# A change to a kernel

A Trainium2 kernel in raw Bass. Each change is traced through the code before it is run; then its result is given, and at the end why.

## The inputs

From the reference program:

~~~python
kernel_name = 'mk_prb_d1_jaxref_r4_dbcecd'
_drawn_inputs = setup_inputs
def setup_inputs(seed: int=0):
    np.random.seed(seed)
    _w = jnp.asarray
    def _L0_attn_setup():
        import jax, jax.numpy as jnp
        import numpy as np
        B, L, D_IN, D_OUT, H, WIN = (1, 512, 256, 256, 16, 64)
        D_H = D_OUT // H
        key = jax.random.key(seed)
        ks = jax.random.split(key, 5)
        s = 0.02
        return {'x': jax.random.normal(ks[0], (B, L, D_IN), dtype=jnp.float32), 'Wq': jax.random.normal(ks[1], (D_IN, D_OUT), dtype=jnp.float32) * s, 'Wk': jax.random.normal(ks[2], (D_IN, D_OUT), dtype=jnp.float32) * s, 'Wv': jax.random.normal(ks[3], (D_IN, D_OUT), dtype=jnp.float32) * s, 'Wo': jax.random.normal(ks[4], (D_OUT, D_IN), dtype=jnp.float32) * s}
    _L0_attn_in = _L0_attn_setup()
    def _L0_ffn_setup():
        import jax, jax.numpy as jnp
        import numpy as np
        EPS = 1e-06
        LN_EPS = 1e-05
        def _absmean_core(W):
            gamma = jnp.mean(jnp.abs(W)) + EPS
            Ws = W / gamma
            Wq = jnp.sign(Ws) * jnp.minimum(jnp.round(jnp.abs(Ws)), 1.0)
            return (Wq, gamma)
        @jax.custom_vjp
        def absmean(W):
            return _absmean_core(W)[0]
        def _absmean_fwd(W):
            Wq, gamma = _absmean_core(W)
            return (Wq, gamma)
        def _absmean_bwd(gamma, g):
            return (g / gamma,)
        absmean.defvjp(_absmean_fwd, _absmean_bwd)
        def layernorm(x, w, b, eps=LN_EPS):
            mu = jnp.mean(x, axis=-1, keepdims=True)
            var = jnp.mean((x - mu) ** 2, axis=-1, keepdims=True)
            return (x - mu) * jax.lax.rsqrt(var + eps) * w + b
        key = jax.random.key(seed)
        k1, k2, k3 = jax.random.split(key, 3)
        d, h = (256, 1024)
        B, T = (8, 512)
        return {'x': jax.random.normal(k1, (B, T, d), jnp.float32), 'W_fc': jax.random.normal(k2, (h, d), jnp.float32), 'ln_w': jnp.ones((h,), jnp.float32), 'ln_b': jnp.zeros((h,), jnp.float32), 'W_proj': jax.random.normal(k3, (d, h), jnp.float32)}
    _L0_ffn_in = _L0_ffn_setup()
    _d = {'L0_attn_x': _L0_attn_in['x'], 'L0_attn_Wq': _L0_attn_in['Wq'], 'L0_attn_Wk': _L0_attn_in['Wk'], 'L0_attn_Wv': _L0_attn_in['Wv'], 'L0_attn_Wo': _L0_attn_in['Wo'], 'L0_ffn_W_fc': _L0_ffn_in['W_fc'], 'L0_ffn_ln_w': _L0_ffn_in['ln_w'], 'L0_ffn_ln_b': _L0_ffn_in['ln_b'], 'L0_ffn_W_proj': _L0_ffn_in['W_proj']}
    _x0 = _d['L0_attn_x']
    _d['L0_attn_x'] = jax.random.normal(jax.random.fold_in(jax.random.key(seed), 1), (8, 512, 256), dtype=_x0.dtype)
    del _x0
    return _d
def setup_inputs(seed=0):
    import zlib
    import numpy as np
    out = dict(_drawn_inputs(seed))
    spreads = {'L0_ffn_ln_w': (1.0, 0.2), 'L0_ffn_ln_b': (0.0, 0.1)}
    factors = {'L0_attn_Wq': 8.0, 'L0_attn_Wk': 8.0, 'L0_attn_Wv': 8.0, 'L0_attn_Wo': 8.0}
    for name, (base, spread) in spreads.items():
        noise = np.random.default_rng([zlib.crc32(name.encode()), seed]).standard_normal(out[name].shape)
        drawn = base * np.exp(spread * noise) if base else spread * noise
        out[name] = jnp.asarray(drawn.astype(out[name].dtype))
    for name, factor in factors.items():
        out[name] = (out[name] * factor).astype(out[name].dtype)
    return out
~~~

## The kernel

This version passes the check below. Parts that the changes do not touch are left out, as marked.

~~~python
import concourse.bass as bass
from concourse import mybir
from contextlib import ExitStack
def attention_and_ternary_ffn(
    nc: bass.Bass,
    x: bass.AP,
    w_q: bass.AP,
    w_k: bass.AP,
    w_v: bass.AP,
    w_o: bass.AP,
    w_fc: bass.AP,
    ln_w: bass.AP,
    ln_b: bass.AP,
    w_proj: bass.AP,
    out: bass.AP,
):
    fp32 = mybir.dt.float32
    fp16 = mybir.dt.float16
    bf16 = mybir.dt.bfloat16
    u32 = mybir.dt.uint32
    ALU = mybir.AluOpType
    ACT = mybir.ActivationFunctionType
    AX = mybir.AxisListType
    P = 128
    NB, L, D = x.shape
    HID = w_fc.shape[1]
    H = 16
    DH = D // H
    W = 64
    NT = L // P
    KD = D // P
    NH = HID // P
    NF = NH // 2
    NJ = L // W
    NP = H // 2
    HALF = NJ // 2
    VC = 2 * DH + 1
    LN_EPS = 1e-5
    EPS = 1e-6
    NEG = -1e38
    SMALLEST = 2.0 ** -100
    ctx = ExitStack()
    with ctx:
        def sb(name, shape, dt):
            return ctx.enter_context(nc.sbuf_tensor(name, shape, dt))
        def sem(name):
            return ctx.enter_context(nc.semaphore(name))
# ... lines 48 to 54 left out
        lnw_s = sb("lnw_s", [P, NH], fp32)
# ... lines 56 to 85 left out
        gel = sb("gel", [P, NF, 2, L], fp32)
# ... lines 87 to 90 left out
        g_hi = sb("g_hi", [P, NH, L], fp16)
        g_lo = sb("g_lo", [P, NH, L], fp16)
        negmax = sb("negmax", [P, NJ, NP], fp32)
        mt = sb("mt", [4 * NP, 2, 3, P], bf16)
        mt_left = sb("mt_left", [4 * NP, 2, 2, P], fp32)
        shift = sb("shift", [P, NJ, NP * P], bf16)
        PB = 3
# ... lines 98 to 108 left out
        moments = sb("moments", [P, NT, 2], fp32)
        msq = sb("msq", [P, NT], fp32)
        var2 = sb("var2", [P, NT], fp32)
# ... lines 112 to 117 left out
        scratch = nc.dram_tensor("qk_scratch", [2, 2, D, L], fp16, kind="Internal").ap()
        big = [ctx.enter_context(nc.psum_tensor(f"big{i}", [P, 2, 512], fp32)) for i in range(3)]
        small = [ctx.enter_context(nc.psum_tensor(f"small{i}", [P, 512], fp32)) for i in range(2)]
        PER = {}
        def event(name, per, unit=1, ahead=0):
            PER[name] = (sem(name), per * unit, unit, per * unit if ahead else 0)
            return name
# ... lines 125 to 137 left out
        proj_done = event("proj_done", NT)
        st_done = event("st_done", NJ)
        pv_done = event("pv_done", NJ)
        ct_done = event("ct_done", 2)
        wo_done = event("wo_done", NT)
        xt_hi_ready = event("xt_hi_ready", 1)
        qk_hi_ready = event("qk_hi_ready", 2)
        v_hi_ready = event("v_hi_ready", 1)
        gelu_ready = event("gelu_ready", NF)
        square_ready = event("square_ready", NF)
        exp_ready = event("exp_ready", NJ)
        p_hi_ready = event("p_hi_ready", NJ, ahead=1)
        ct_hi_ready = event("ct_hi_ready", 2)
        xn_ready = event("xn_ready", 1)
# ... lines 152 to 154 left out
        v_ready = event("v_ready", 1)
        g_hi_ready = event("g_hi_ready", NH)
        g_ready = event("g_ready", NH)
        max_ready = event("max_ready", NJ, ahead=1)
        mt_ready = event("mt_ready", 2, ahead=1)
        halves_ready = event("halves_ready", 1)
        moments_ready = event("moments_ready", 1, ahead=1)
        var_ready = event("var_ready", 1)
        proj_added = event("proj_added", NT, ahead=1)
        ffn_ready = event("ffn_ready", NT)
        rden_ready = event("rden_ready", NJ)
        ctx_ready = event("ctx_ready", NJ, ahead=1)
        ct_ready = event("ct_ready", 2, ahead=1)
        y_ready = event("y_ready", NT, ahead=1)
        ln_step = event("ln_step", 2)
        back_step = event("back_step", 9)
        res_ready = event("res_ready", 1)
        rstd_ready = event("rstd_ready", 1)
        rstd2_ready = event("rstd2_ready", 1)
        SUMS = 2 * (NF - 1)
        sum_ready = event("sum_ready", SUMS)
        ON_POOL = (2, 5)
        p_lo_pool = event("p_lo_pool", len(ON_POOL))
        p_lo_dve = event("p_lo_dve", NJ - len(ON_POOL))
        w_loaded = sem("w_loaded")
        fc_loaded = sem("fc_loaded")
        ln_loaded = sem("ln_loaded")
        pool_const = sem("pool_const")
        consts_ready = sem("consts_ready")
        dve_pre = sem("dve_pre")
        red_ready = sem("red_ready")
# ... lines 186 to 188 left out
        csum_done = sem("csum_done")
        weights_ready = sem("weights_ready")
        proj_t_ready = sem("proj_t_ready")
        csum_ready = sem("csum_ready")
        def count(b, name, n):
            _, per, unit, start = PER[name]
            return b * per + (n * unit + start)
        def wait(eng, b, name, n):
            eng.wait_ge(PER[name][0], count(b, name, n))
        def sig(name):
            return PER[name][0], PER[name][2]
        def start_ahead(eng, *names):
            for name in names:
                eng.sem_inc(PER[name][0], PER[name][3])
        FRONT = [("xt", 0), ("qk", 0), ("qk", 1), ("v", 0), ("fc", 0), ("fc", 1), ("fc", 2), ("fc", 3)]
        BOTH = [("sa", 0), ("sa", 1), ("sa", 2), ("mom", 0), ("sa", 3), ("xt", 0), ("sa", 4), ("mt", 0),
                ("proj", 0), ("sa", 5), ("sa", 6), ("proj", 1), ("sa", 7), ("qk", 0), ("mt", 1), ("st", 0),
                ("st", 1), ("proj", 2), ("st", 2), ("pv", 0), ("st", 3), ("pv", 1), ("qk", 1), ("st", 4),
                ("pv", 2), ("st", 5), ("pv", 3), ("proj", 3), ("st", 6), ("pv", 4), ("ct", 0), ("st", 7),
                ("pv", 5), ("pv", 6), ("pv", 7), ("v", 0), ("fc", 0), ("fc", 1), ("ct", 1), ("fc", 2),
                ("wo", 0), ("wo", 1), ("fc", 3), ("wo", 2), ("wo", 3)]
        BACK = [j for j in BOTH if j not in FRONT]
        READ_OUT = {"xt": xt_ready, "qk": qk_ready, "v": v_ready, "fc": gelu_ready, "sa": max_ready,
                    "mt": mt_ready, "mom": moments_ready, "proj": proj_added, "st": p_hi_ready,
                    "pv": ctx_ready, "ct": ct_ready, "wo": y_ready}
        IN_BIG = ("xt", "qk", "v", "fc", "sa", "st")
        slot = {}
        for ring, is_big in ((big, True), (small, False)):
            for i, j in enumerate([j for j in BOTH if (j[0] in IN_BIG) == is_big]):
                slot[j] = ring[i % len(ring)]
        def wait_slot(eng, b, order, i):
# ... lines 220 to 224 left out
            elif order is not FRONT:
                backs = [j for j in BOTH if slot[j] is mine and j not in FRONT]
                fronts = [j for j in BOTH if slot[j] is mine and j in FRONT]
                kind, n = backs[-1]
                assert PER[READ_OUT[kind]][3]
# ... lines 230 to 235 left out
        def _(sp):
            def load_x(b):
                sp.dma_start(x_in[:], x[b].rearrange("(t p) d -> p t d", p=P)).then_inc(*sig(x_loaded))
            def write_scratch(b, s):
                for part, ready in enumerate((qk_hi_ready, qk_ready)):
                    wait(sp, b, ready, s + 1)
                    sp.dma_start(scratch[s, part].rearrange("(k p) n -> p k n", p=P),
                                 qk_split[:, s, :, part]).then_inc(*sig(scratch_written[s]))
# ... lines 244 to 257 left out
            def shift_values(b):
                for part, ready in enumerate((v_hi_ready, v_ready)):
                    wait(sp, b, ready, 1)
                    sp.dma_start(v_odd[0:W, part, 1:NT], v_even[W:P, part, 0:NT - 1]).then_inc(*sig(v_shifted))
                    sp.dma_start(v_odd[W:P, part], v_even[0:W, part]).then_inc(*sig(v_shifted))
            def load_shift(b, h):
                wait(sp, b, mt_ready, h + 1)
                for c in range(3):
                    sp.dma_start(shift[W + c:W + c + 1, h * HALF:(h + 1) * HALF, :], mt[:, h, c, :]).then_inc(
                        *sig(shift_loaded[h]))
            def store(b):
                for t in range(NT):
                    wait(sp, b, y_ready, t + 1)
                    sp.dma_start(out[b, t * P:(t + 1) * P, :], y_out[:, t]).then_inc(*sig(stored))
# ... lines 272 to 287 left out
            with sp.Fori(0, NB - 1) as b:
# ... lines 289 to 302 left out
                load_x(nxt)
                wait(sp, b, st_done, NJ)
                load_stacks(b + 1)
                shift_values(b + 1)
# ... lines 307 to 313 left out
        def _(pool):
            g = nc.gpsimd
            steps = [0]
            def step(ins):
                steps[0] += 1
                ins.then_inc(pool_const, 1)
                pool.wait_ge(pool_const, steps[0])
            def token_rstd(b):
                wait(pool, b, veps_ready, 1)
                g.tensor_tensor(rstd[:], veps[:], expo[:], ALU.pow).then_inc(*sig(rstd_ready))
            def hidden_rstd(b):
                wait(pool, b, var_ready, 1)
                g.tensor_tensor(rstd2[:], var2[:], expo[:], ALU.pow).then_inc(*sig(rstd2_ready))
            def residual(b):
                wait(pool, b, x_loaded, 1)
                wait(pool, b, proj_added, 0)
                g.tensor_tensor(res[:], x_in[:], csum[:, 1:2, :].broadcast_to([P, NT, D]), ALU.add).then_inc(
                    *sig(res_ready))
            def hidden_sums(b):
                for i in range(1, NF):
                    for kind, src, ready in ((0, gel, gelu_ready), (1, gsq, square_ready)):
                        wait(pool, b, ready, i + 1)
                        if i > 1:
                            wait(pool, b, sum_ready, 2 * (i - 1) + kind - 1)
                        first = src[:, 0] if i == 1 else gsum[:, kind]
                        g.tensor_tensor(gsum[:, kind], first, src[:, i], ALU.add).then_inc(*sig(sum_ready))
            def lower_part(b, j):
                wait(pool, b, p_hi_ready, j + 1)
                g.tensor_tensor(p_lo[:, j % PB], probs[:, j % PB], p_hi[:, j % PB], ALU.subtract).then_inc(
                    *sig(p_lo_pool))
            step(g.memset(ident[:], 0.0))
# ... lines 345 to 370 left out
            step(g.affine_select(out=sh, in_=sh, compare_op=ALU.not_equal, fill=1.0, base=0,
                                 pattern=[[0, NJ * H], [1, W]], channel_multiplier=-1))
            step(g.memset(q_stack[:].bitcast(u32), 0))
            step(g.memset(k_stack[:, :, 0:W].bitcast(u32), 0))
            step(g.memset(v_odd[0:W, :, 0], 0.0))
            step(g.memset(v_even[:, 0, :, :, 2 * DH:], 1.0))
            g.memset(v_even[:, 1, :, :, 2 * DH:], 0.0).then_inc(consts_ready, 1)
            pool.wait_ge(csum_ready, 1)
            residual(0)
            hidden_sums(0)
            with pool.Fori(0, NB - 1) as b:
                for v in [count(b, name, n) for name, n in (
                        (var_ready, 1), (p_hi_ready, ON_POOL[0] + 1), (p_hi_ready, ON_POOL[1] + 1))] + [
                        count(b + 1, name, n) for name, n in (
                            (veps_ready, 1), (x_loaded, 1), (proj_added, 0), (gelu_ready, 2), (gelu_ready, 3),
                            (gelu_ready, 4), (sum_ready, 1), (sum_ready, 2), (sum_ready, 3), (sum_ready, 4))]:
                    pool.compute_val(v)
                token_rstd(b + 1)
                hidden_rstd(b)
                for j in ON_POOL:
                    lower_part(b, j)
                residual(b + 1)
                hidden_sums(b + 1)
            last = NB - 1
            hidden_rstd(last)
            for j in ON_POOL:
                lower_part(last, j)
        @block.scalar
        def _(act):
            s = nc.scalar
            def xt_upper(b):
                wait(act, b, xt_done, 1)
                s.activation(xt_hi[:], slot["xt", 0][:], ACT.Copy).then_inc(*sig(xt_hi_ready))
            def qk_upper(b, i):
                wait(act, b, qk_done, i + 1)
                s.activation(qk_split[:, i, :, 0, :], slot["qk", i][:], ACT.Copy).then_inc(*sig(qk_hi_ready))
            def v_upper(b):
                wait(act, b, v_done, 1)
                s.activation(v_even[:, 0, :, :, 0:2 * DH],
                             slot["v", 0][:].rearrange("p k (t i d) -> p (k t) i d", i=NP, d=2 * DH),
                             ACT.Copy).then_inc(*sig(v_hi_ready))
            def gelu(b, i):
                wait(act, b, fc_done, i + 1)
                s.activation(gel[:, i], slot["fc", i][:], ACT.Gelu).then_inc(*sig(gelu_ready))
            def square(b, i):
                wait(act, b, gelu_ready, i + 1)
                s.activation(gsq[:, i], gel[:, i], ACT.Square).then_inc(*sig(square_ready))
            def exp(b, j):
                wait(act, b, st_done, j + 1)
                if j >= PB:
                    wait(act, b, pv_done, j - PB + 1)
                st = slot["st", j][:].rearrange("p a (u n) -> p (a u) n", n=P)
                s.activation(probs[:, j % PB], st, ACT.Exp, scale=exp_scale[:, 0:1]).then_inc(*sig(exp_ready))
                s.activation(p_hi[:, j % PB], st, ACT.Exp, scale=exp_scale[:, 0:1]).then_inc(*sig(p_hi_ready))
            def context_upper(b, h):
                wait(act, b, ct_done, h + 1)
                s.activation(ct_hi[:].rearrange("p u (j q) -> p j u q", q=W)[:, h * HALF:(h + 1) * HALF],
                             slot["ct", h][:].rearrange("p (j u q) -> p j u q", u=2, q=W),
                             ACT.Copy).then_inc(*sig(ct_hi_ready))
            def both(b, front, back):
                f = b + 1
                if front:
                    xt_upper(f)
                    qk_upper(f, 0)
                for j in range(4):
                    exp(b, j)
                if front:
                    qk_upper(f, 1)
                for j in range(4, 7):
                    exp(b, j)
                context_upper(b, 0)
                exp(b, 7)
                if front:
                    v_upper(f)
                    gelu(f, 0)
                    gelu(f, 1)
                context_upper(b, 1)
                if front:
                    square(f, 0)
                    square(f, 1)
                    gelu(f, 2)
                    square(f, 2)
                    gelu(f, 3)
                    square(f, 3)
            start_ahead(act, p_hi_ready)
            xt_upper(0)
            qk_upper(0, 0)
            qk_upper(0, 1)
            v_upper(0)
            for i in range(NF):
                gelu(0, i)
                square(0, i)
            with act.Fori(0, NB - 1) as b:
                both(b, True, True)
            both(NB - 1, False, True)
        @block.vector
        def _(dve):
            v = nc.vector
            pre = [0]
            def link_pre(ins):
                pre[0] += 1
                ins.then_inc(dve_pre, 1)
                dve.wait_ge(dve_pre, pre[0])
            def link(ins, b, name, n):
                ins.then_inc(*sig(name))
                wait(dve, b, name, n)
            def statistics(b):
                wait(dve, b, x_loaded, 1)
                for t in range(NT):
                    last = v.bn_stats(bn6[:, t], x_in[:, t])
                link(last, b, ln_step, 1)
                v.memset(veps[:], 0.0)
                for t in range(NT):
                    last = v.bn_aggr(mv[:, t], bn6[:, t])
                link(last, b, ln_step, 2)
                v.tensor_scalar(veps[:], mv[:, :, 1], LN_EPS, None, ALU.add).then_inc(*sig(veps_ready))
            def normalize(b):
                wait(dve, b, rstd_ready, 1)
                for t in range(NT):
                    last = v.tensor_scalar(xn[:, t], x_in[:, t], mv[:, t, 0:1], rstd[:, t:t + 1],
                                           ALU.subtract, ALU.mult)
                last.then_inc(*sig(xn_ready))
            def xt_lower(b):
                wait(dve, b, xt_hi_ready, 1)
                v.tensor_tensor(xt_lo[:], slot["xt", 0][:], xt_hi[:], ALU.subtract).then_inc(*sig(xt_ready))
            def qk_lower(b, i):
                wait(dve, b, qk_hi_ready, i + 1)
                v.tensor_tensor(qk_split[:, i, :, 1, :], slot["qk", i][:], qk_split[:, i, :, 0, :],
                                ALU.subtract).then_inc(*sig(qk_ready))
            def v_lower(b):
                wait(dve, b, v_hi_ready, 1)
                v.tensor_tensor(v_even[:, 1, :, :, 0:2 * DH],
                                slot["v", 0][:].rearrange("p k (t i d) -> p (k t) i d", i=NP, d=2 * DH),
                                v_even[:, 0, :, :, 0:2 * DH], ALU.subtract).then_inc(*sig(v_ready))
            def split_gelu(b, i):
                wait(dve, b, gelu_ready, i + 1)
                for a in range(2):
                    v.tensor_scalar(g_hi[:, 2 * i + a], gel[:, i, a], lnw_s[:, 2 * i + a:2 * i + a + 1], None,
                                    ALU.mult).then_inc(*sig(g_hi_ready))
                for a in range(2):
                    wait(dve, b, g_hi_ready, 2 * i + a + 1)
                    v.scalar_tensor_tensor(out=g_lo[:, 2 * i + a], in0=gel[:, i, a],
                                           scalar=lnw_s[:, 2 * i + a:2 * i + a + 1], in1=g_hi[:, 2 * i + a],
                                           op0=ALU.mult, op1=ALU.subtract).then_inc(*sig(g_ready))
            def maximum(b, j):
                wait(dve, b, sa_done, j + 1)
                v.tensor_reduce(negmax[:, j], slot["sa", j][:].rearrange("p a (u k) -> p (a u) k", k=P),
                                AX.X, ALU.max, negate=True).then_inc(*sig(max_ready))
            def split_maxima(b, h):
                wait(dve, b, mt_done, h + 1)
                row = slot["mt", h][0:4 * NP, 0:P]
                link(v.tensor_copy(mt[:, h, 0], row), b, back_step, 3 * (1 + h) + 1)
                link(v.tensor_tensor(mt_left[:, h, 0], row, mt[:, h, 0], ALU.subtract), b, back_step, 3 * (1 + h) + 2)
                link(v.tensor_copy(mt[:, h, 1], mt_left[:, h, 0]), b, back_step, 3 * (1 + h) + 3)
                v.tensor_tensor(mt[:, h, 2], mt_left[:, h, 0], mt[:, h, 1], ALU.subtract).then_inc(*sig(mt_ready))
            def add_halves(b):
                wait(dve, b, sum_ready, SUMS)
                v.tensor_tensor(gsum2[:], gsum[:, :, 0], gsum[:, :, 1], ALU.add).then_inc(*sig(halves_ready))
            def hidden_moments(b):
                wait(dve, b, mom_done, 1)
                v.tensor_scalar(moments[:], slot["mom", 0][:, 0:2 * NT].rearrange("p (t a) -> p t a", a=2),
                                1.0 / HID, None, ALU.mult).then_inc(*sig(moments_ready))
                wait(dve, b, moments_ready, 1)
                link(v.tensor_tensor(msq[:], moments[:, :, 0], moments[:, :, 0], ALU.mult), b, back_step, 1)
                link(v.tensor_tensor(var2[:], moments[:, :, 1], msq[:], ALU.subtract), b, back_step, 2)
                v.tensor_scalar(var2[:], var2[:], 0.0, LN_EPS, ALU.max, ALU.add).then_inc(*sig(var_ready))
            def hidden_scales(b):
                wait(dve, b, rstd2_ready, 1)
                v.tensor_scalar(rs2[:], rstd2[:], pow2[:, 4:5], None, ALU.mult)
                link(v.scalar_tensor_tensor(out=nrm2[:], in0=moments[:, :, 0], scalar=-1.0, in1=rstd2[:],
                                            op0=ALU.mult, op1=ALU.mult), b, back_step, 3)
            def add_projection(b, t):
                wait(dve, b, proj_done, t + 1)
                if t == 0:
                    wait(dve, b, res_ready, 1)
                v.scalar_tensor_tensor(out=y_tmp[:, t], in0=slot["proj", t][:, 0:D], scalar=rs2[:, t:t + 1],
                                       in1=res[:, t], op0=ALU.mult, op1=ALU.add).then_inc(*sig(proj_added))
                wait(dve, b, proj_added, t + 1)
                v.scalar_tensor_tensor(out=y_ffn[:, t], in0=csum[:, 0], scalar=nrm2[:, t:t + 1],
                                       in1=y_tmp[:, t], op0=ALU.mult, op1=ALU.add).then_inc(*sig(ffn_ready))
            def lower_part(b, j):
                if j not in ON_POOL:
                    wait(dve, b, p_hi_ready, j + 1)
                    v.tensor_tensor(p_lo[:, j % PB], probs[:, j % PB], p_hi[:, j % PB], ALU.subtract).then_inc(
                        *sig(p_lo_dve))
            def scale_context(b, j):
                wait(dve, b, pv_done, j + 1)
                pv = slot["pv", j][:, 0:NP * VC].rearrange("p (u c) -> p u c", c=VC)
                v.reciprocal(rden[:, j], pv[:, :, 2 * DH]).then_inc(*sig(rden_ready))
                wait(dve, b, rden_ready, j + 1)
                for a in range(2):
                    part = slice(a * W, (a + 1) * W)
                    last = v.tensor_tensor(ctxn[part, j], pv[part, :, a * DH:(a + 1) * DH],
                                           rden[part, j].unsqueeze(2).broadcast_to([W, NP, DH]), ALU.mult)
                last.then_inc(*sig(ctx_ready))
            def context_lower(b, h):
                wait(dve, b, ct_hi_ready, h + 1)
                v.tensor_tensor(ct_lo[:].rearrange("p u (j q) -> p j u q", q=W)[:, h * HALF:(h + 1) * HALF],
                                slot["ct", h][:].rearrange("p (j u q) -> p j u q", u=2, q=W),
                                ct_hi[:].rearrange("p u (j q) -> p j u q", q=W)[:, h * HALF:(h + 1) * HALF],
                                ALU.subtract).then_inc(*sig(ct_ready))
            def add_attention(b, t):
                wait(dve, b, wo_done, t + 1)
                if t == 0:
                    wait(dve, b, stored, 0)
                    wait(dve, b, ffn_ready, NT)
                v.scalar_tensor_tensor(out=y_out[:, t], in0=slot["wo", t][:, 0:D], scalar=attn_scale[:, 0:1],
                                       in1=y_ffn[:, t], op0=ALU.mult, op1=ALU.add).then_inc(*sig(y_ready))
            def both(b, front):
                f = b + 1
                if front:
                    statistics(f)
                maximum(b, 0)
                maximum(b, 1)
                add_halves(b)
                maximum(b, 2)
                if front:
                    wait(dve, b, xt_done, 1)
                    normalize(f)
                hidden_moments(b)
                maximum(b, 3)
                if front:
                    xt_lower(f)
                maximum(b, 4)
                hidden_scales(b)
                split_maxima(b, 0)
                add_projection(b, 0)
                maximum(b, 5)
                maximum(b, 6)
                add_projection(b, 1)
                maximum(b, 7)
                if front:
                    qk_lower(f, 0)
                split_maxima(b, 1)
                lower_part(b, 0)
                add_projection(b, 2)
                lower_part(b, 1)
                scale_context(b, 0)
                lower_part(b, 2)
                scale_context(b, 1)
                lower_part(b, 3)
                if front:
                    qk_lower(f, 1)
                scale_context(b, 2)
                lower_part(b, 4)
                scale_context(b, 3)
                add_projection(b, 3)
                lower_part(b, 5)
                scale_context(b, 4)
                lower_part(b, 6)
                context_lower(b, 0)
                scale_context(b, 5)
                lower_part(b, 7)
                scale_context(b, 6)
                scale_context(b, 7)
                if front:
                    v_lower(f)
                    split_gelu(f, 0)
                context_lower(b, 1)
                if front:
                    split_gelu(f, 1)
                add_attention(b, 0)
                add_attention(b, 1)
                if front:
                    split_gelu(f, 2)
                add_attention(b, 2)
                add_attention(b, 3)
                if front:
                    split_gelu(f, 3)
            start_ahead(dve, max_ready, mt_ready, moments_ready, proj_added, ctx_ready, ct_ready, y_ready)
            statistics(0)
            dve.wait_ge(w_loaded, 64)
            v.tensor_reduce(red[:, 0:4], w_raw.rearrange("p a k n -> p a (k n)"), AX.X, ALU.max,
                            apply_absolute_value=True)
            dve.wait_ge(ln_loaded, 32)
            v.tensor_reduce(red[:, 4:5], lnw[:], AX.X, ALU.max, apply_absolute_value=True).then_inc(red_ready, 1)
            normalize(0)
            dve.wait_ge(fc_loaded, 32)
            v.tensor_reduce(red[:, 5:6], fc_raw.rearrange("p k n -> p (k n)"), AX.X, ALU.add,
                            apply_absolute_value=True)
            v.tensor_reduce(red[:, 6:7], proj_raw.rearrange("p k n -> p (k n)"), AX.X, ALU.add,
                            apply_absolute_value=True).then_inc(red_ready, 1)
            dve.wait_ge(red_done, 1)
            link_pre(v.tensor_scalar(scaled[:, 0:5], redall[:, 0:5], SMALLEST, None, ALU.max))
            link_pre(v.tensor_scalar(pow2[:].bitcast(u32), scaled[:, 0:5].bitcast(u32), 0x7F800000, None,
                                     ALU.bitwise_and))
            link_pre(v.reciprocal(inv2[:], pow2[:]))
            v.tensor_scalar(exp_scale[:], pow2[:, 0:1], pow2[:, 1:2], DH ** -0.5, ALU.mult, ALU.mult)
            v.tensor_scalar(attn_scale[:], pow2[:, 2:3], pow2[:, 3:4], None, ALU.mult)
            v.tensor_scalar(lnw_s[:], lnw[:], inv2[:, 4:5], None, ALU.mult)
            for i in range(4):
                last = v.tensor_scalar(w_hi[:, i], w_raw[:, i], inv2[:, i:i + 1], None, ALU.mult)
            link_pre(last)
            for i in range(4):
                last = v.scalar_tensor_tensor(out=w_lo[:, i], in0=w_raw[:, i], scalar=inv2[:, i:i + 1],
                                              in1=w_hi[:, i], op0=ALU.mult, op1=ALU.subtract)
            last.then_inc(weights_ready, 1)
            xt_lower(0)
            dve.wait_ge(red_done, 2)
            link_pre(v.tensor_scalar(scaled[:, 5:7], redall[:, 5:7], 1.0 / (D * HID), EPS, ALU.mult, ALU.add))
            v.tensor_scalar(theta[:], scaled[:, 5:7], 0.5, None, ALU.mult)
            link_pre(v.tensor_scalar(ntheta[:], scaled[:, 5:7], -0.5, None, ALU.mult))
            bl = below.rearrange("p (k n) -> p k n", k=KD)
            link_pre(v.tensor_scalar(bl, fc_raw, ntheta[:, 0:1], None, ALU.is_lt))
            v.scalar_tensor_tensor(out=fc_t[:], in0=fc_raw, scalar=theta[:, 0:1], in1=bl,
                                   op0=ALU.is_gt, op1=ALU.subtract).then_inc(weights_ready, 1)
            qk_lower(0, 0)
            qk_lower(0, 1)
            dve.wait_ge(weights_ready, 2)
            bl = below.rearrange("p (k n) -> p k n", k=NH)
            link_pre(v.tensor_scalar(bl, proj_raw, ntheta[:, 1:2], None, ALU.is_lt))
            v.scalar_tensor_tensor(out=proj_t32, in0=proj_raw, scalar=theta[:, 1:2], in1=bl,
                                   op0=ALU.is_gt, op1=ALU.subtract).then_inc(proj_t_ready, 1)
            dve.wait_ge(proj_t_ready, 1)
            v.tensor_copy(proj_t[:], proj_t32).then_inc(weights_ready, 1)
            v_lower(0)
            dve.wait_ge(crow_done, 1)
            v.tensor_copy(crow[:], small[0][0:1, :]).then_inc(crow_ready, 1)
            dve.wait_ge(csum_done, 1)
            v.tensor_copy(csum[:].rearrange("p a n -> p (a n)"), small[1][:]).then_inc(csum_ready, 1)
            for i in range(NF):
                split_gelu(0, i)
            with dve.Fori(0, NB - 1) as b:
                both(b, True)
            both(NB - 1, False)
        @block.tensor
        def _(pe):
            mm = nc.tensor.matmul
            PARTS = ((0, 0), (0, 1), (1, 0))
            xt = (xt_hi, xt_lo)
            wt = (w_hi, w_lo)
            gt = (g_hi, g_lo)
            cts = (ct_hi, ct_lo)
            ps_hl = (p_hi, p_lo)
            def job(b, kind, n):
                ps = slot[kind, n]
                if kind == "xt":
                    wait(pe, b, xn_ready, 1)
                    for k in range(KD):
# ... lines 710 to 712 left out
                    last.then_inc(*sig(xt_done))
                elif kind == "qk":
                    if n == 0:
                        wait(pe, b, xt_ready, 1)
                    for m in range(KD):
                        i = 0
                        for k in range(KD):
                            for pw, px in PARTS:
                                last = mm(ps[:, m], wt[pw][:, n, k, m * P:(m + 1) * P], xt[px][:, k],
                                          start=(i == 0), stop=(i == 3 * KD - 1))
                                i += 1
                    last.then_inc(*sig(qk_done))
                elif kind == "v":
                    for t in range(NT):
                        i = 0
                        for k in range(KD):
                            for px, pw in PARTS:
                                last = mm(ps[:, t // 2, (t % 2) * D:(t % 2 + 1) * D],
                                          xt[px][:, k, t * P:(t + 1) * P], wt[pw][:, 2, k],
                                          start=(i == 0), stop=(i == 3 * KD - 1))
                                i += 1
# ... lines 734 to 786 left out
                elif kind == "pv":
                    if n in ON_POOL:
                        wait(pe, b, p_lo_pool, ON_POOL.index(n) + 1)
                    else:
                        wait(pe, b, p_lo_dve, n + 1 - sum(j < n for j in ON_POOL))
                    if n == 0:
                        wait(pe, b, v_shifted, 4)
# ... lines 794 to 814 left out
            def run(b, order):
                for i, (kind, n) in enumerate(order):
                    wait_slot(pe, b, order, i)
                    job(b + 1 if (kind, n) in FRONT and order is not FRONT else b, kind, n)
            pe.wait_ge(pool_const, 3)
            for i, (kind, n) in enumerate(FRONT):
                if kind == "qk" and n == 0:
                    pe.wait_ge(weights_ready, 1)
                if kind == "fc" and n == 0:
                    pe.wait_ge(weights_ready, 2)
                wait_slot(pe, 0, FRONT, i)
                job(0, kind, n)
# ... lines 827 to 833 left out
            pe.wait_ge(crow_ready, 1)
            mm(small[1][:], ones[0:1, :], crow[:], start=True, stop=True).then_inc(csum_done, 1)
            pe.wait_ge(csum_ready, 1)
            pe.wait_ge(weights_ready, 3)
            with pe.Fori(0, NB - 1) as b:
                run(b, BOTH)
            run(NB - 1, BACK)
_OUT_SHAPE = (8, 512, 256)
def kernel(**inputs):
# ... lines 843 to 847 left out
    def by_pair(w):
        return w.reshape(256, 8, 2, 16).transpose(0, 2, 3, 1).reshape(256, 256)
# ... lines 850 to 862 left out
    for name, a in laid.items():
        a = _np.ascontiguousarray(a)
        arrays[f"in_{name}"] = a
        args.append(nc.dram_tensor(f"in_{name}", a.shape, mybir.dt.from_np(a.dtype), kind="ExternalInput").ap())
    args.append(nc.dram_tensor("out_0", _OUT_SHAPE, mybir.dt.float32, kind="ExternalOutput").ap())
# ... lines 868 to 871 left out
~~~

## The check

Each version is built for the chip and then run in the instruction-level simulator with its race detector on. The run must end, and the outputs must be finite and agree with the reference within bounds. A version can fail by a data race, a semaphore race, a deadlock, NaN or inf, wrong values, a read of memory that it has not written, or a refusal by the build. The simulator fills memory that was never written with NaN and refuses most reads of bytes that still belong to an earlier tile.

## Change 1, to the kernel above

~~~diff
--- before.py
+++ after.py
@@ -173,7 +173,7 @@
         rstd2_ready = event("rstd2_ready", 1)
         SUMS = 2 * (NF - 1)
         sum_ready = event("sum_ready", SUMS)
-        ON_POOL = (2, 5)
+        ON_POOL = (1, 3, 5)
         p_lo_pool = event("p_lo_pool", len(ON_POOL))
         p_lo_dve = event("p_lo_dve", NJ - len(ON_POOL))
         w_loaded = sem("w_loaded")
@@ -201,12 +201,12 @@
             for name in names:
                 eng.sem_inc(PER[name][0], PER[name][3])
         FRONT = [("xt", 0), ("qk", 0), ("qk", 1), ("v", 0), ("fc", 0), ("fc", 1), ("fc", 2), ("fc", 3)]
-        BOTH = [("sa", 0), ("sa", 1), ("sa", 2), ("mom", 0), ("sa", 3), ("xt", 0), ("sa", 4), ("mt", 0),
-                ("proj", 0), ("sa", 5), ("sa", 6), ("proj", 1), ("sa", 7), ("qk", 0), ("mt", 1), ("st", 0),
-                ("st", 1), ("proj", 2), ("st", 2), ("pv", 0), ("st", 3), ("pv", 1), ("qk", 1), ("st", 4),
-                ("pv", 2), ("st", 5), ("pv", 3), ("proj", 3), ("st", 6), ("pv", 4), ("ct", 0), ("st", 7),
-                ("pv", 5), ("pv", 6), ("pv", 7), ("v", 0), ("fc", 0), ("fc", 1), ("ct", 1), ("fc", 2),
-                ("wo", 0), ("wo", 1), ("fc", 3), ("wo", 2), ("wo", 3)]
+        BOTH = [("sa", 0), ("sa", 1), ("sa", 2), ("sa", 3), ("xt", 0), ("sa", 4), ("mt", 0), ("qk", 0),
+                ("sa", 5), ("sa", 6), ("qk", 1), ("sa", 7), ("mom", 0), ("proj", 0), ("mt", 1), ("st", 0),
+                ("proj", 1), ("st", 1), ("st", 2), ("pv", 0), ("proj", 2), ("st", 3), ("pv", 1), ("st", 4),
+                ("pv", 2), ("proj", 3), ("st", 5), ("pv", 3), ("st", 6), ("pv", 4), ("st", 7), ("fc", 0),
+                ("pv", 5), ("fc", 1), ("pv", 6), ("ct", 0), ("pv", 7), ("v", 0), ("wo", 0), ("fc", 2),
+                ("wo", 1), ("ct", 1), ("fc", 3), ("wo", 2), ("wo", 3)]
         BACK = [j for j in BOTH if j not in FRONT]
         READ_OUT = {"xt": xt_ready, "qk": qk_ready, "v": v_ready, "fc": gelu_ready, "sa": max_ready,
                     "mt": mt_ready, "mom": moments_ready, "proj": proj_added, "st": p_hi_ready,
@@ -380,7 +380,7 @@
             hidden_sums(0)
             with pool.Fori(0, NB - 1) as b:
                 for v in [count(b, name, n) for name, n in (
-                        (var_ready, 1), (p_hi_ready, ON_POOL[0] + 1), (p_hi_ready, ON_POOL[1] + 1))] + [
+                        (var_ready, 1), *((p_hi_ready, j + 1) for j in ON_POOL))] + [
                         count(b + 1, name, n) for name, n in (
                             (veps_ready, 1), (x_loaded, 1), (proj_added, 0), (gelu_ready, 2), (gelu_ready, 3),
                             (gelu_ready, 4), (sum_ready, 1), (sum_ready, 2), (sum_ready, 3), (sum_ready, 4))]:
@@ -427,31 +427,37 @@
                 s.activation(ct_hi[:].rearrange("p u (j q) -> p j u q", q=W)[:, h * HALF:(h + 1) * HALF],
                              slot["ct", h][:].rearrange("p (j u q) -> p j u q", u=2, q=W),
                              ACT.Copy).then_inc(*sig(ct_hi_ready))
-            def both(b, front, back):
+            def gelu_upper(b, i):
+                wait(act, b, gelu_ready, i + 1)
+                for a in range(2):
+                    s.activation(g_hi[:, 2 * i + a], gel[:, i, a], ACT.Copy,
+                                 scale=lnw_s[:, 2 * i + a:2 * i + a + 1]).then_inc(*sig(g_hi_ready))
+            def both(b, front):
                 f = b + 1
+                gelu_upper(b, 2)
+                gelu_upper(b, 3)
                 if front:
                     xt_upper(f)
                     qk_upper(f, 0)
-                for j in range(4):
+                    qk_upper(f, 1)
+                for j in range(NJ):
                     exp(b, j)
                 if front:
-                    qk_upper(f, 1)
-                for j in range(4, 7):
-                    exp(b, j)
+                    gelu(f, 0)
                 context_upper(b, 0)
-                exp(b, 7)
-                if front:
+                if front:
+                    gelu(f, 1)
                     v_upper(f)
-                    gelu(f, 0)
-                    gelu(f, 1)
-                context_upper(b, 1)
-                if front:
                     square(f, 0)
                     square(f, 1)
                     gelu(f, 2)
+                context_upper(b, 1)
+                if front:
+                    gelu_upper(f, 0)
+                    gelu(f, 3)
                     square(f, 2)
-                    gelu(f, 3)
                     square(f, 3)
+                    gelu_upper(f, 1)
             start_ahead(act, p_hi_ready)
             xt_upper(0)
             qk_upper(0, 0)
@@ -460,9 +466,12 @@
             for i in range(NF):
                 gelu(0, i)
                 square(0, i)
+            act.wait_ge(weights_ready, 1)
+            gelu_upper(0, 0)
+            gelu_upper(0, 1)
             with act.Fori(0, NB - 1) as b:
-                both(b, True, True)
-            both(NB - 1, False, True)
+                both(b, True)
+            both(NB - 1, False)
         @block.vector
         def _(dve):
             v = nc.vector
@@ -502,13 +511,9 @@
                 v.tensor_tensor(v_even[:, 1, :, :, 0:2 * DH],
                                 slot["v", 0][:].rearrange("p k (t i d) -> p (k t) i d", i=NP, d=2 * DH),
                                 v_even[:, 0, :, :, 0:2 * DH], ALU.subtract).then_inc(*sig(v_ready))
-            def split_gelu(b, i):
-                wait(dve, b, gelu_ready, i + 1)
+            def gelu_lower(b, i):
+                wait(dve, b, g_hi_ready, 2 * i + 2)
                 for a in range(2):
-                    v.tensor_scalar(g_hi[:, 2 * i + a], gel[:, i, a], lnw_s[:, 2 * i + a:2 * i + a + 1], None,
-                                    ALU.mult).then_inc(*sig(g_hi_ready))
-                for a in range(2):
-                    wait(dve, b, g_hi_ready, 2 * i + a + 1)
                     v.scalar_tensor_tensor(out=g_lo[:, 2 * i + a], in0=gel[:, i, a],
                                            scalar=lnw_s[:, 2 * i + a:2 * i + a + 1], in1=g_hi[:, 2 * i + a],
                                            op0=ALU.mult, op1=ALU.subtract).then_inc(*sig(g_ready))
@@ -519,9 +524,9 @@
             def split_maxima(b, h):
                 wait(dve, b, mt_done, h + 1)
                 row = slot["mt", h][0:4 * NP, 0:P]
-                link(v.tensor_copy(mt[:, h, 0], row), b, back_step, 3 * (1 + h) + 1)
-                link(v.tensor_tensor(mt_left[:, h, 0], row, mt[:, h, 0], ALU.subtract), b, back_step, 3 * (1 + h) + 2)
-                link(v.tensor_copy(mt[:, h, 1], mt_left[:, h, 0]), b, back_step, 3 * (1 + h) + 3)
+                link(v.tensor_copy(mt[:, h, 0], row), b, back_step, 5 * h + 1)
+                link(v.tensor_tensor(mt_left[:, h, 0], row, mt[:, h, 0], ALU.subtract), b, back_step, 5 * h + 2)
+                link(v.tensor_copy(mt[:, h, 1], mt_left[:, h, 0]), b, back_step, 5 * h + 3)
                 v.tensor_tensor(mt[:, h, 2], mt_left[:, h, 0], mt[:, h, 1], ALU.subtract).then_inc(*sig(mt_ready))
             def add_halves(b):
                 wait(dve, b, sum_ready, SUMS)
@@ -531,14 +536,14 @@
                 v.tensor_scalar(moments[:], slot["mom", 0][:, 0:2 * NT].rearrange("p (t a) -> p t a", a=2),
                                 1.0 / HID, None, ALU.mult).then_inc(*sig(moments_ready))
                 wait(dve, b, moments_ready, 1)
-                link(v.tensor_tensor(msq[:], moments[:, :, 0], moments[:, :, 0], ALU.mult), b, back_step, 1)
-                link(v.tensor_tensor(var2[:], moments[:, :, 1], msq[:], ALU.subtract), b, back_step, 2)
+                link(v.tensor_tensor(msq[:], moments[:, :, 0], moments[:, :, 0], ALU.mult), b, back_step, 4)
+                link(v.tensor_tensor(var2[:], moments[:, :, 1], msq[:], ALU.subtract), b, back_step, 5)
                 v.tensor_scalar(var2[:], var2[:], 0.0, LN_EPS, ALU.max, ALU.add).then_inc(*sig(var_ready))
             def hidden_scales(b):
                 wait(dve, b, rstd2_ready, 1)
                 v.tensor_scalar(rs2[:], rstd2[:], pow2[:, 4:5], None, ALU.mult)
                 link(v.scalar_tensor_tensor(out=nrm2[:], in0=moments[:, :, 0], scalar=-1.0, in1=rstd2[:],
-                                            op0=ALU.mult, op1=ALU.mult), b, back_step, 3)
+                                            op0=ALU.mult, op1=ALU.mult), b, back_step, 9)
             def add_projection(b, t):
                 wait(dve, b, proj_done, t + 1)
                 if t == 0:
@@ -578,65 +583,61 @@
                                        in1=y_ffn[:, t], op0=ALU.mult, op1=ALU.add).then_inc(*sig(y_ready))
             def both(b, front):
                 f = b + 1
-                if front:
-                    statistics(f)
                 maximum(b, 0)
                 maximum(b, 1)
-                add_halves(b)
+                if front:
+                    statistics(f)
                 maximum(b, 2)
+                maximum(b, 3)
                 if front:
                     wait(dve, b, xt_done, 1)
                     normalize(f)
+                maximum(b, 4)
+                split_maxima(b, 0)
+                if front:
+                    xt_lower(f)
+                gelu_lower(b, 2)
+                maximum(b, 5)
+                if front:
+                    qk_lower(f, 0)
+                maximum(b, 6)
+                gelu_lower(b, 3)
+                if front:
+                    qk_lower(f, 1)
+                add_halves(b)
+                maximum(b, 7)
                 hidden_moments(b)
-                maximum(b, 3)
-                if front:
-                    xt_lower(f)
-                maximum(b, 4)
+                split_maxima(b, 1)
                 hidden_scales(b)
-                split_maxima(b, 0)
                 add_projection(b, 0)
-                maximum(b, 5)
-                maximum(b, 6)
+                lower_part(b, 0)
                 add_projection(b, 1)
-                maximum(b, 7)
-                if front:
-                    qk_lower(f, 0)
-                split_maxima(b, 1)
-                lower_part(b, 0)
+                lower_part(b, 2)
+                scale_context(b, 0)
                 add_projection(b, 2)
-                lower_part(b, 1)
-                scale_context(b, 0)
-                lower_part(b, 2)
                 scale_context(b, 1)
-                lower_part(b, 3)
-                if front:
-                    qk_lower(f, 1)
+                lower_part(b, 4)
                 scale_context(b, 2)
-                lower_part(b, 4)
+                add_projection(b, 3)
                 scale_context(b, 3)
-                add_projection(b, 3)
-                lower_part(b, 5)
+                lower_part(b, 6)
                 scale_context(b, 4)
-                lower_part(b, 6)
+                lower_part(b, 7)
+                scale_context(b, 5)
+                scale_context(b, 6)
                 context_lower(b, 0)
-                scale_context(b, 5)
-                lower_part(b, 7)
-                scale_context(b, 6)
                 scale_context(b, 7)
+                add_attention(b, 0)
                 if front:
                     v_lower(f)
-                    split_gelu(f, 0)
+                add_attention(b, 1)
+                if front:
+                    gelu_lower(f, 0)
                 context_lower(b, 1)
-                if front:
-                    split_gelu(f, 1)
-                add_attention(b, 0)
-                add_attention(b, 1)
-                if front:
-                    split_gelu(f, 2)
                 add_attention(b, 2)
                 add_attention(b, 3)
                 if front:
-                    split_gelu(f, 3)
+                    gelu_lower(f, 1)
             start_ahead(dve, max_ready, mt_ready, moments_ready, proj_added, ctx_ready, ct_ready, y_ready)
             statistics(0)
             dve.wait_ge(w_loaded, 64)
@@ -688,8 +689,8 @@
             v.tensor_copy(crow[:], small[0][0:1, :]).then_inc(crow_ready, 1)
             dve.wait_ge(csum_done, 1)
             v.tensor_copy(csum[:].rearrange("p a n -> p (a n)"), small[1][:]).then_inc(csum_ready, 1)
-            for i in range(NF):
-                split_gelu(0, i)
+            gelu_lower(0, 0)
+            gelu_lower(0, 1)
             with dve.Fori(0, NB - 1) as b:
                 both(b, True)
             both(NB - 1, False)
~~~

### Trace

1. The diff, in order.
- `ON_POOL` becomes `(1, 3, 5)`: `p_lo_pool` counts 3 per batch, `p_lo_dve` 5.
- `BOTH` is permuted: the rings `big` (3 tiles) and `small` (2 tiles) are dealt anew.
- `pool.compute_val` gets three `p_hi_ready` values.
- ScalarE: new `gelu_upper` writes `g_hi` and signals `g_hi_ready`; `both` is reordered; the prologue gains `act.wait_ge(weights_ready, 1)`.
- VectorE: `split_gelu` becomes `gelu_lower` (only `g_lo`); `back_step` is renumbered; `both` and the prologue are reordered.

2. `p_lo` counts. VectorE runs 0, 2, 4, 6, 7. The tensor queue waits for `n + 1 - sum(j < n ...)`: pv0 1, pv2 2, pv4 3, pv6 4, pv7 5. These match the order of the increments. Pool runs 1, 3, 5 against index+1 = 1, 2, 3.

3. Are the three `p_lo` slots reused too early?
- `lower_part(b, 4)` (slot 1) follows `scale_context(b, 1)`, which waited for pv1.
- 6 (slot 0) follows context 3, and 7 (slot 1) follows context 4.
- Pool's 3 (slot 0) waits for `p_hi_ready` 4, raised by `exp(b, 3)` after `pv_done` 1. Pool's 5 likewise follows pv2.
- Pool's 1 and VectorE's 0 and 2 follow the whole previous batch, since ScalarE waited for `ct_done` 2.

No slot is overwritten early.

4. Dealing of `big` (24 jobs): sa0,1,2 → 0,1,2; sa3 0; xt 1; sa4 2; qk0 0; sa5 1; sa6 2; qk1 0; sa7 1; st0 2; st1 0; st2 1; st3 2; st4 0; st5 1; st6 2; st7 0; fc0 1; fc1 2; v 0; fc2 1; fc3 2.
`small` (21): mt0 0, mom 1, proj0 0, mt1 1, proj1 0, pv0 1, proj2 0, pv1 1, pv2 0, proj3 1, pv3 0, pv4 1, pv5 0, pv6 1, ct0 0, pv7 1, wo0 0, wo1 1, ct1 0, wo2 1, wo3 0.
The last back users are st7, st5, st6 and wo3, wo2. `p_hi_ready` and `y_ready` both have `ahead=1`, so the printed assert holds. `wait_slot` is partly left out.

5. Prologue: qk0, qk1 and v now all share big0. qk1 needs `qk_lower(0, 0)`, which on VectorE stands after `xt_lower(0)` and the `fc_t` work; the printed lines there wait for nothing of qk1. `qk_upper(0, 0)` precedes `qk_upper(0, 1)`. fc2 on big1 needs gelu 0. No cycle in the printed lines.

6. Does the first half of a batch cycle?
- xt needs `xn_ready`: `normalize(f)` comes after maximum 3, and sa3 precedes xt. Its `rstd` needs `statistics(f)`, earlier on VectorE.
- qk0 needs `xt_lower(f)`, after maximum 4 and `split_maxima(b, 0)`; sa4 and mt0 precede qk0.
- sa5 on big1 needs `xt_ready`. qk1 needs `qk_lower(f, 0)`, after maximum 5; sa5 precedes qk1.
- mom needs `add_halves`, placed before maximum 7. proj0 needs `g_lo` from `gelu_lower(b, 3)`, also earlier.
- mt1 reuses mom's tile after `moments_ready`.

All these waits point backwards.

7. Middle:
- proj1 needs `add_projection(b, 0)`, which needs `rstd2` from Pool; `hidden_rstd` precedes Pool's lower parts.
- `lower_part(b, 0)` stands before `add_projection(b, 1)`; st0 is issued before proj1.
- `lower_part(b, 2)` needs st2, issued before pv0.
- proj2 follows pv0 and has its tile after `proj_added` 2.
- proj3 needs context 1; pv4 needs `add_projection(b, 3)`, which precedes `scale_context(b, 3)`.
- fc0 (big1 after st5) needs exp 5, which needs pv2. fc1 needs exp 6, which needs pv3.

Each is issued in time.

8. Tail: wo0 and wo1 now precede ct1.
- By the printed `HALF` slices, ct0 covers tokens 0–255, and wo0 and wo1 cover 0–255, so the data exists. The wait inside `job` for "wo" is left out; no guess is made.
- ct1 reuses wo0's tile, needing `add_attention(b, 0)`, placed before `v_lower`. wo1 needs context 7, earlier still.
- wo2 needs `add_attention(b, 1)`, behind `v_lower(f)`. That needs `v_upper`, behind `gelu(f, 1)`; fc1 and v are issued by then.
- `context_lower(b, 1)` stands behind `gelu_lower(f, 0)`, which needs `gelu_upper(f, 0)`, behind `context_upper(b, 1)` and `gelu(f, 2)`. These need ct1 and fc2, both issued before wo2.
- `gelu_lower(f, 1)` needs gelu 1 only, though it queues behind `gelu(f, 3)`; fc3 follows ct1 and needs gelu 1 for its tile.

No cycle shows.

9. `g_hi` has a new writer engine. Can ScalarE overwrite it under projections of b? VectorE formerly stood behind `add_projection(b, 3)`. Now `gelu_upper(f, 0)` follows `context_upper(b, 1)`, which waited `ct_done` 2. ct1 stands after proj3 on the tensor queue, and the Trainium skill's TensorE page says matmuls complete in program order. `gelu_upper(b, 2)` at the batch's start follows the previous batch's ct1 in the same way. `gelu_lower` readers are older: ct1 needs context 7, later on VectorE. The projections read `g_hi` behind `g_ready`, whose increments follow `wait(dve, b, g_hi_ready, 2 * i + 2)`, if `job` waits on it; that line is left out.

10. `gel` lifetime. `gelu(f, 2)` overwrites `gel[:, 2]` after fc2, issued behind pv7, long after `gelu_lower(b, 2)`. `gelu(f, 0)` follows fc0, behind mom, hence behind `add_halves(b)` and all Pool sums of b; `gsq` closes by the same chain. In the remainder run, `gelu_upper(b, 2)` and 3 precede the `if front` part, so all 8 `g_hi` columns exist.

11. `lnw_s` on ScalarE: written on VectorE before `w_lo`, with a `link_pre` between, and `weights_ready` reaches 1 on the last `w_lo`. ScalarE waits for that before its first read. The scale is a `[128,1]` SBUF operand, a form the ScalarE page describes, and the fp16 output goes to SBUF. Any rounding difference is absorbed by `g_lo`, computed from the stored `g_hi`.

12. `back_step` in new order: split 0 takes 1, 2, 3; moments 4, 5; split 1 5*1+1..3 = 6, 7, 8; scales 9. The total of 9 equals `event("back_step", 9)`, all on one engine.

13. Early qk1: does `write_scratch(b + 1, 1)` overwrite DRAM still being loaded for b? `load_stacks` and the sa waits are left out. qk0 already ran before st0; both now run after sa4. `v_even` closes: v follows pv7, and the odd copy was awaited at pv0 (`v_shifted` 4).

14. `ct_hi`: `context_upper(b, 1)` writes tokens 256–511, and it follows ct1, hence wo0 and wo1. `ct_lo` follows `ct_hi_ready` 2, so it is ordered too.

15. Weighing. No printed line yields a race, a cycle or a miscount. The riskiest new access is ScalarE's write of `g_hi` for the next batch, closed by `wait(act, b, ct_done, h + 1)` in `context_upper(b, 1)`. The doubt that remains is in unseen waits, chiefly wo before ct1. The forecast is a pass.

Verdict before the run: it passes the check (chance of passing: 77 in 100).

### Result

The version passed the check.

## Why change 1 passed

A near version deadlocked:

~~~text
DeadlockException: Deadlock detected!
simulate(): machine quiescent with 46 timeline(s) still parked — deadlock:
  core 0 I-1315: parked on SemWait { wait: SyncWait { sync_type: semaphore, id: 130, ant_name: Some("xt_ready"), wait_mode: sem_ge_reg, wait_value: None, wait_reg: Some("PE_tmp_1284") }, receive_overhead_ns: 29 }
  core 0 I-1333: parke
~~~

From that version to this one:

~~~diff
--- before.py
+++ after.py
@@ -525,7 +525,7 @@
                 wait(dve, b, mt_done, h + 1)
                 row = slot["mt", h][0:4 * NP, 0:P]
-                link(v.tensor_copy(mt[:, h, 0], row), b, back_step, 3 * (1 + h) + 1)
-                link(v.tensor_tensor(mt_left[:, h, 0], row, mt[:, h, 0], ALU.subtract), b, back_step, 3 * (1 + h) + 2)
-                link(v.tensor_copy(mt[:, h, 1], mt_left[:, h, 0]), b, back_step, 3 * (1 + h) + 3)
+                link(v.tensor_copy(mt[:, h, 0], row), b, back_step, 5 * h + 1)
+                link(v.tensor_tensor(mt_left[:, h, 0], row, mt[:, h, 0], ALU.subtract), b, back_step, 5 * h + 2)
+                link(v.tensor_copy(mt[:, h, 1], mt_left[:, h, 0]), b, back_step, 5 * h + 3)
                 v.tensor_tensor(mt[:, h, 2], mt_left[:, h, 0], mt[:, h, 1], ALU.subtract).then_inc(*sig(mt_ready))
             def add_halves(b):
@@ -537,6 +537,6 @@
                                 1.0 / HID, None, ALU.mult).then_inc(*sig(moments_ready))
                 wait(dve, b, moments_ready, 1)
-                link(v.tensor_tensor(msq[:], moments[:, :, 0], moments[:, :, 0], ALU.mult), b, back_step, 1)
-                link(v.tensor_tensor(var2[:], moments[:, :, 1], msq[:], ALU.subtract), b, back_step, 2)
+                link(v.tensor_tensor(msq[:], moments[:, :, 0], moments[:, :, 0], ALU.mult), b, back_step, 4)
+                link(v.tensor_tensor(var2[:], moments[:, :, 1], msq[:], ALU.subtract), b, back_step, 5)
                 v.tensor_scalar(var2[:], var2[:], 0.0, LN_EPS, ALU.max, ALU.add).then_inc(*sig(var_ready))
             def hidden_scales(b):
@@ -544,5 +544,5 @@
                 v.tensor_scalar(rs2[:], rstd2[:], pow2[:, 4:5], None, ALU.mult)
                 link(v.scalar_tensor_tensor(out=nrm2[:], in0=moments[:, :, 0], scalar=-1.0, in1=rstd2[:],
-                                            op0=ALU.mult, op1=ALU.mult), b, back_step, 3)
+                                            op0=ALU.mult, op1=ALU.mult), b, back_step, 9)
             def add_projection(b, t):
                 wait(dve, b, proj_done, t + 1)
~~~

The easiest place to break was the `back_step` chain. `link` signals and then waits on VectorE itself for the absolute value `count(b, name, n)`, so each number must equal the instruction's place in program order. The code decides this.

The new `both` runs `split_maxima(b, 0)`, `hidden_moments(b)`, `split_maxima(b, 1)`, `hidden_scales(b)`. The printed numbers follow: 1, 2, 3; 4, 5; `5 * h + 1` to `5 * h + 3` with h = 1, that is 6, 7, 8; then 9, equal to `event("back_step", 9)`.

The near version kept `3 * (1 + h) + 1`. Its first copy in batch 0 raises the count to 1 and waits for 4, and the increments that could reach 4 stand behind that wait on the same queue. `xt_lower(f)` comes next on VectorE and never signals `xt_ready`. The message's wait on `xt_ready` by register `PE_tmp_1284` fits the tensor queue at `("qk", 0)`; it is likely a consequence, since the shown text is cut before any `back_step` wait.

In the kernel before the change the old numbers were safe by order: `hidden_moments` took 1, 2, `hidden_scales` 3, and the two splits 4 to 9.

On a chip. No chip run of this version is shown, and a pass in the simulator leaves that open.

The trace in hindsight. The forecast was right, and step 12 decided it: it recounted `back_step` in the new order as 1 to 9, which are the lines the near version lacked.

One detail is false. Step 1 says of VectorE that "the prologue are reordered"; no line changes place there. Four `split_gelu(0, i)` calls become `gelu_lower(0, 0)` and `gelu_lower(0, 1)`, and the lower parts of chunks 2 and 3 go into `both`. Step 8 is loose where it says that `gelu_lower(f, 1)` needs gelu 1 only: it waits for `g_hi_ready` 4 from `gelu_upper(f, 1)`, and that call is the one that queues behind `gelu(f, 3)`. The conclusion there stands.

Step 15 named the `g_hi` write as the riskiest access, not the chain of step 12. Steps 4, 8, 9 and 13 left parts open on `wait_slot`, `job` and `load_stacks`. For the simulated run the pass settles those doubts: wo0 and wo1 before ct1, `g_ready` before the projections, and the earlier qk1 scratch write.

To carry over. When a change reorders blocks that signal and then wait on one shared counter by absolute number, recount every number in the new program order and check the total against the declared count per trip.
